# A change to a kernel

A Trainium2 kernel in raw Bass. Each change is traced through the code before it is run; then its result is given, and at the end why.

## The inputs

The reference program's inputs, by name, type and shape:

~~~text
L0_attn_x: float32 [16, 1024, 256]
L0_attn_ln_gamma: float32 [256]
L0_attn_ln_beta: float32 [256]
L0_attn_Wq: float32 [256, 256]
L0_attn_bq: float32 [256]
L0_attn_Wk: float32 [256, 256]
L0_attn_bk: float32 [256]
L0_attn_Wv: float32 [256, 256]
L0_attn_bv: float32 [256]
L0_attn_Wo: float32 [256, 256]
L0_attn_bo: float32 [256]
L0_ffn_combine_weights: float32 [2048, 8]
L0_ffn_top_idx: int32 [512, 8]
L0_ffn_W1: float32 [8, 256, 1024]
L0_ffn_b1: float32 [8, 1024]
L0_ffn_W2: float32 [8, 1024, 256]
L0_ffn_b2: float32 [8, 256]
L0_c: float32 [16, 256]
L0_wmod: float32 [256, 1536]
~~~

## The kernel

This version passes the check below. Parts that the changes do not touch are left out, as marked.

~~~python
from contextlib import ExitStack
import concourse.bass as bass
import numpy as np
from concourse import mybir
F32 = mybir.dt.float32
BF16 = mybir.dt.bfloat16
I32 = mybir.dt.int32
U32 = mybir.dt.uint32
ALU = mybir.AluOpType
ACT = mybir.ActivationFunctionType
AX = mybir.AxisListType
P = 128
HEADS = 16
NG = 4
HG = HEADS // NG
DMA = 16
EPS = 1e-5
NMOD = 7
M_SA, M_CA1, M_A2, M_GA, M_SB, M_CB1, M_GB = range(NMOD)
Q_TERMS = (0, 1, 2, 0, 1, 0)
K_TERMS = (0, 0, 0, 1, 1, 2)
MASKED = -1.0e30
def wait_apart(eng, sem, value):
    eng.wait_ge(sem, value)
    eng.nop(nofuse=True)
def reuse(eng, sem, value):
    if not isinstance(value, int) or value > 0:
        eng.wait_ge(sem, value)
def split3(eng, link, src, hi, rest, mid, lo):
    link(eng.tensor_copy(hi, src))
    link(eng.tensor_tensor(rest, src, hi, ALU.subtract))
    link(eng.tensor_copy(mid, rest))
    return eng.tensor_tensor(lo, rest, mid, ALU.subtract)
def build(nc, a, out):
    x = a["L0_attn_x"]
    B, L, D = x.shape
    DH = D // HEADS
    T = L // P
    KC = D // P
    ROWS = len(Q_TERMS) * DH
    _, E, = a["L0_ffn_combine_weights"].shape
    SEL = a["L0_ffn_combine_weights"].shape[0]
    C = a["L0_ffn_top_idx"].shape[0]
    FF = a["L0_ffn_W1"].shape[2]
    SB = SEL // L
    assert (DH, KC, ROWS) == (16, 2, 96) and L == 1024 and B % 2 == 0 and SEL == SB * L
    mods_d = nc.dram_tensor("mods", [B, NMOD, D], F32, kind="Internal").ap()
    out_bias_d = nc.dram_tensor("out_bias_parts", [B, 3, D], BF16, kind="Internal").ap()
    b2_d = nc.dram_tensor("b2_parts", [3, E * D], BF16, kind="Internal").ap()
    q_d = nc.dram_tensor("q_parts", [B, NG, 3, DH * HG, L], BF16, kind="Internal").ap()
    k_d = nc.dram_tensor("k_parts", [B, NG, 3, DH * HG, L], BF16, kind="Internal").ap()
    v_d = nc.dram_tensor("v_ones", [B, NG, P, T * HG * 2 * DH], F32, kind="Internal").ap()
    max_d = nc.dram_tensor("neg_max", [NG, 3, HG * T, P], BF16, kind="Internal").ap()
    att_d = nc.dram_tensor("att", [B, NG, P, L], F32, kind="Internal").ap()
    rec_d = nc.dram_tensor("rec_sums", [B, HEADS, L], F32, kind="Internal").ap()
    tok_d = nc.dram_tensor("tok_rows", [SEL, D + E], F32, kind="Internal").ap()
    sum_d = nc.dram_tensor("sum_rows", [SEL + P, D], F32, kind="Internal").ap()
    with ExitStack() as outer:
        keep = lambda n, s, d: outer.enter_context(nc.sbuf_tensor(n, s, d))
# ... lines 60 to 65 left out
        ps = outer.enter_context(nc.psum_tensor("ps", [P, 8, 512], F32))
        with ExitStack() as front:
            early = lambda n, s, d: front.enter_context(nc.sbuf_tensor(n, s, d))
# ... lines 69 to 74 left out
            phase1(nc, x, ps, ident, cos_t, sin_t, w_all, bcol, rsx, nmx, mods_d, q_d, k_d, v_d)
        phase2(nc, B, L, ps, ident, mask, q_d, k_d, v_d, max_d, att_d)
        phase3(nc, x, ps, ident, wo, ones3, rsx, nmx, mods_d, out_bias_d, att_d, rec_d, sum_d, out)
        phase4(nc, a, SB, ps, ident, mask, ones3, mods_d, b2_d, tok_d, sum_d, out)
def phase0(nc, a, ps, ident, mask, cos_t, sin_t, w_all, wo, bcol, ones3, mods_d, out_bias_d, b2_d, tok_d):
    B, _, D = mods_d.shape
    KC = D // P
    E = tok_d.shape[1] - D
    DH = D // HEADS
    L = cos_t.shape[1]
    T = L // P
    HALF_DH = DH // 2
    scale = DH ** -0.5
    with ExitStack() as ctx:
        sb = lambda n, s, d: ctx.enter_context(nc.sbuf_tensor(n, s, d))
        sem = lambda n: ctx.enter_context(nc.semaphore(n))
# ... lines 91 to 99 left out
        bvx = sb("bvx", [P, KC, B], F32)
        rope = sb("rope", [P, T, 2 * DH], F32)
        rope_x = sb("rope_x", [P, 2, T, P], F32)
        w_raw_p = sb("w_raw_p", [P, KC, 4, P], F32)
# ... lines 104 to 153 left out
        LOADED = DMA * (len(loads) + len(small))
# ... lines 155 to 170 left out
        def _(act):
            act.wait_ge(loaded, LOADED)
            nc.scalar.activation(e[:, :], c[:, :], ACT.Exp, scale=-1.0).then_inc(exp_done, 1)
            for n, tab in enumerate((cos_t, sin_t)):
                for half in range(2):
                    act.wait_ge(tab_done, 2 * n + half + 1)
                    nc.scalar.copy(tab[:, half * 512:half * 512 + 512], ps[:, 6 + half, :]).then_inc(tab_copied, 1)
# ... lines 178 to 213 left out
        def _(dve):
            n = [0]
            def link(ins):
                n[0] += 1
                ins.then_inc(chain, 1)
                dve.wait_ge(chain, n[0])
# ... lines 220 to 232 left out
            for tab in range(2):
                src = rope[:, :, tab * DH:(tab + 1) * DH:2].rearrange("p t (i o) -> p t i o", o=1)
                for g in range(NG):
                    ins = dve.tensor_copy(rope_x[:, tab, :, 32 * g:32 * g + 32].rearrange("p t (i h) -> p t i h", h=HG),
# ... lines 237 to 275 left out
def phase1(nc, x, ps, ident, cos_t, sin_t, w_all, bcol, rsx, nmx, mods_d, q_d, k_d, v_d):
    B, L, D = x.shape
    T = L // P
    KC = D // P
    NV = HG * 2 * (D // HEADS)
    W = 512
    NP = 4
    STORES = 2 * 2 * NG
    RING = 3
    PS_X, PS_QK, PS_V = 0, 2, 6
    assert L == 2 * W and T == 2 * NP
    with ExitStack() as ctx:
        sb = lambda n, s, d: ctx.enter_context(nc.sbuf_tensor(n, s, d))
        sem = lambda n: ctx.enter_context(nc.semaphore(n))
# ... lines 290 to 324 left out
        def parts(n, part):
            b, pr = n // NP, n % NP
            blk, which = pr // 2, pr % 2
            return stage[:, b % 2, part, 2 * which:2 * which + 2, blk * W:(blk + 1) * W]
        START = -23
        END = B * T + 6
        def batch_at(s, lead):
            b, k = (s + lead) // T, (s + lead) % T
            return (b, k) if 0 <= b < B else (None, None)
        def normed_in(s):
            b, k = batch_at(s, 5)
            if b is not None and k < 7:
                yield ((0, 1), (2, 3), (), (4,), (5,), (6,), (7,))[k], b
        def turned_in(s):
            return normed_in(s - 1)
        @block.sync
        def _(sp):
            def load(b):
                r = b % RING
                if b == RING:
                    sp.wait_ge(first_done, T)
                elif b > RING:
                    sp.wait_ge(h_done, (b - RING) * T)
                sp.dma_start(xin[:, r], x[b].rearrange("(t p) d -> p t d", p=P)).then_inc(x_in[r], DMA)
                sp.dma_start(mods[:, r], mods_d[b, 0:2, :].partition_broadcast(P)) \
                  .then_inc(mod_in[r], DMA)
# ... lines 351 to 374 left out
        def _(dve):
            def take_x(b, k):
                r = b % RING
                if k == 0:
                    dve.wait_ge(x_in[r], (b // RING + 1) * DMA)
                    reuse(dve, agx_done, b)
                for t in (2 * k, 2 * k + 1):
                    ins = dve.bn_stats(stx[:, t, :], xin[:, r, t, :])
                ins.then_inc(stx_done, 1)
            def join_x(b):
                dve.wait_ge(stx_done, 4 * b + 4)
                for t in range(T):
                    ins = dve.bn_aggr(agx[:, b % 2, t, :], stx[:, t, :])
                ins.then_inc(agx_done, 1)
            def invert_x(b):
                dve.wait_ge(sdx_done, b + 1)
                dve.reciprocal(rsx[:, b, :], sd[:, 0, :]).then_inc(rsx_done, 1)
                dve.wait_ge(rsx_done, b + 1)
                dve.scalar_tensor_tensor(nmx[:, b, :], agx[:, b % 2, :, 0], -1.0, rsx[:, b, :], ALU.mult, ALU.mult) \
                   .then_inc(statx, 1)
            def take_h(b, t):
                if t == 0:
                    reuse(dve, agh_done, b)
                if b == 0:
                    dve.wait_ge(h_mul, t + 1)
                    dve.tensor_tensor(h[:, 0, t, :], h[:, 0, t, :], mods[:, 0, M_SA, :], ALU.add).then_inc(first_done, 1)
                    dve.wait_ge(first_done, t + 1)
                else:
                    dve.wait_ge(h_done, (b - 1) * T + t + 1)
                dve.bn_stats(sth[:, t, :], h[:, b % 2, t, :]).then_inc(sth_done, 1)
            def join_h(b):
                dve.wait_ge(sth_done, b * T + T)
                for t in range(T):
                    ins = dve.bn_aggr(agh[:, b % 2, t, :], sth[:, t, :])
                ins.then_inc(agh_done, 1)
            def invert_h(b):
                p = b % 2
                dve.wait_ge(sdh_done, b + 1)
                dve.reciprocal(rsh[:, p, :], sd[:, 1, :]).then_inc(rsh_done, 1)
                dve.wait_ge(rsh_done, b + 1)
                dve.scalar_tensor_tensor(nmh[:, p, :], agh[:, p, :, 0], -1.0, rsh[:, p, :], ALU.mult, ALU.mult) \
                   .then_inc(stath, 1)
            def multiply(n):
                blk, which = n % NP // 2, n % 2
                dve.wait_ge(qk_done, n + 1)
                reuse(dve, rope_done, n)
                at = slice(blk * W, (blk + 1) * W)
                for m, table in ((m1, cos_t), (m2, sin_t)):
                    for e in range(2):
                        c = 2 * which + e
                        ins = dve.scalar_tensor_tensor(m[:, e, :], ps[:, PS_QK + c, :], bcol[:, c:c + 1], table[:, at],
                                                       ALU.add, ALU.mult)
                ins.then_inc(rope_mul, 1)
            def combine(n):
                s = n % 2
                dve.wait_ge(rope_mul, n + 1)
                reuse(dve, rest_done, n - 1)
                dve.tensor_tensor(qr[:, s, 0, :], m1[:, 0, :], m2[:, 1, :], ALU.subtract)
                dve.tensor_tensor(qr[:, s, 1, :], m1[:, 1, :], m2[:, 0, :], ALU.add).then_inc(rope_done, 1)
            def take_rest(n):
                dve.wait_ge(hi_done, n + 1)
                reuse(dve, lo_done, n - 1)
                dve.tensor_tensor(rest[:, n % 2], qr[:, n % 2], parts(n, 0), ALU.subtract).then_inc(rest_done, 1)
# ... lines 438 to 466 left out
        def _(act):
            def root(b, which, ag, ready, done):
                reuse(act, rsh_done if which else rsx_done, b)
                act.wait_ge(ready, b + 1)
                nc.scalar.activation(sd[:, which, :], ag[:, b % 2, :, 1], ACT.Sqrt, bias=eps[:, :]).then_inc(done, 1)
            def first_norm(b, t):
                if t == 0:
                    act.wait_ge(statx, b + 1)
                nc.scalar.activation(xin[:, b % RING, t, :], xin[:, b % RING, t, :], ACT.Identity,
                                     bias=nmx[:, b, t:t + 1], scale=rsx[:, b, t:t + 1]).then_inc(h1_done, 1)
            def second_norm(b, t):
                p = b % 2
                if t == 0:
                    act.wait_ge(stath, b + 1)
                nc.scalar.activation(h[:, p, t, :], h[:, p, t, :], ACT.Identity, bias=nmh[:, p, t:t + 1],
                                     scale=rsh[:, p, t:t + 1]).then_inc(xn_done, 1)
            def copy_x(b, t):
                act.wait_ge(xt_done, b * T + t + 1)
                blk, at = t // 4, t % 4
                if at == 0:
                    reuse(act, v_done, (b - 1) * T + 4 * blk + 4)
                nc.scalar.copy(x_t[:, blk, :, at * P:(at + 1) * P],
                               ps[:, PS_X + t % 2, 0:D].rearrange("p (k n) -> p k n", k=KC)).then_inc(xt_copied, 1)
            def copy_v(b, t):
                p = b % 2
                act.wait_ge(v_done, b * T + t + 1)
                if t == 0:
                    reuse(act, v_stored[p], b // 2 * (DMA * NG))
                dst = v_st[:, p, :, t, :].rearrange("p g (h n) -> p g h n", h=HG)[:, :, :, 0:D // HEADS]
                nc.scalar.copy(dst, ps[:, PS_V + t % 2, 0:D].rearrange("p (g h n) -> p g h n", g=NG, h=HG)) \
                  .then_inc(v_copied, 1)
            def high(n):
                act.wait_ge(rope_done, n + 1)
                b = n // NP
                if n % NP == 0:
                    reuse(act, stage_stored[b % 2], b // 2 * (DMA * STORES))
                nc.scalar.copy(parts(n, 0), qr[:, n % 2]).then_inc(hi_done, 1)
            def middle(n):
                act.wait_ge(rest_done, n + 1)
                nc.scalar.copy(parts(n, 1), rest[:, n % 2]).then_inc(mid_done, 1)
# ... lines 507 to 536 left out
            def modulate(b, t):
                p, r = b % 2, b % RING
                if t == 0:
                    pool.wait_ge(mod_in[r], (b // RING + 1) * DMA)
                reuse(pool, xt_done, (b - 2) * T + t + 1)
                pool.wait_ge(h1_done, b * T + t + 1)
                pool.tensor_tensor(h[:, p, t, :], xin[:, r, t, :], mods[:, r, M_CA1, :], ALU.mult).then_inc(h_mul, 1)
                if b > 0:
                    pool.wait_ge(h_mul, b * T + t + 1)
                    pool.tensor_tensor(h[:, p, t, :], h[:, p, t, :], mods[:, r, M_SA, :], ALU.add).then_inc(h_done, 1)
            def low(n):
                pool.wait_ge(mid_done, n + 1)
                pool.tensor_tensor(parts(n, 2), rest[:, n % 2], parts(n, 1), ALU.subtract).then_inc(lo_done, 1)
            def slot(s):
                b, k = batch_at(s, 16)
                if b is not None:
                    modulate(b, k)
                n = (s - 6) // 2
                if s % 2 == 0 and 0 <= n < B * NP:
                    low(n)
# ... lines 557 to 561 left out
            def turn_x(b, t):
                pe.wait_ge(xn_done, b * T + t + 1)
                reuse(pe, xt_copied, b * T + t - 1)
                for k in range(KC):
                    ins = pe.transpose(ps[:, PS_X + t % 2, k * P:(k + 1) * P], h[:, b % 2, t, k * P:(k + 1) * P], ident[:, :])
                ins.then_inc(xt_done, 1)
            def project(n):
                b, blk, which = n // NP, n % NP // 2, n % 2
                pe.wait_ge(xt_copied, b * T + 4 * blk + 4)
                reuse(pe, rope_mul, n - 1)
                for e in range(2):
                    c = 2 * which + e
                    for k in range(KC):
                        ins = pe.matmul(ps[:, PS_QK + c, :], w_all[:, k, c * P:(c + 1) * P], x_t[:, blk, k, :],
                                        start=(k == 0), stop=(k == KC - 1))
                ins.then_inc(qk_done, 1)
            def values(b, t):
                reuse(pe, v_copied, b * T + t - 1)
                o = ps[:, PS_V + t % 2, 0:D]
                for k in range(KC):
                    ins = pe.matmul(o, x_t[:, t // 4, k, t % 4 * P:t % 4 * P + P], w_all[:, k, 2 * D:3 * D],
                                    start=(k == 0), stop=(k == KC - 1))
                ins.then_inc(v_done, 1)
            def slot(s):
                if s >= 0 and s % 2 == 0:
                    project(s // 2)
                if s >= 0 and s % 2 == 1:
                    for t in (s % T - 1, s % T):
                        values(s // T, t)
                for tiles, b in turned_in(s):
                    for t in tiles:
                        turn_x(b, t)
            for s in range(START, B * T):
                slot(s)
def phase2(nc, B, L, ps, ident, mask, q_d, k_d, v_d, max_d, att_d):
    T = L // P
    DH = q_d.shape[3] // HG
    ROWS = len(Q_TERMS) * DH
    AUG = ROWS + 3
    HALF = L // 2
    PIECES = []
    for c in range(2):
        block = lambda j, at: (j, at, max(j * P, c * HALF), (c + 1) * HALF - max(j * P, c * HALF))
        PIECES += [(c, [block(j, 0)]) for j in range(4 * c + 1)]
        PIECES += [(c, [block(4 * c + 1, 0), block(4 * c + 3, 384)]), (c, [block(4 * c + 2, 0)])]
    diag = lambda piece: piece[1][0][0] >= 4 * piece[0]
    width = lambda piece: sum(w for _, _, _, w in piece[1])
    NPC = len(PIECES)
    NEXP = NPC * HG
    cut = lambda pieces: sum(len(p[1]) for p in pieces if diag(p))
    NSEL = cut(PIECES)
    LAG = 2
    FIRST_HALF = 3
    RING = 5
# ... lines 616 to 618 left out
    SLOTS = [[four(0, 0), four(4, HALF)], pairs(1, 0)]
# ... lines 620 to 626 left out
    TURN = 4
    SLOTS.insert(TURN, None)
    NS = len(SLOTS)
    NR = NS - 1
    real = lambda s: s - (s > TURN)
    FILLS = []
# ... lines 633 to 635 left out
    NLD = 9
    PS_A, PS_B, PS_O = 0, 4, 7
    BANKS = 3
    UNITS = NG
    AHEAD = 2
    with ExitStack() as ctx:
        sb = lambda n, s, d: ctx.enter_context(nc.sbuf_tensor(n, s, d))
        sem = lambda n: ctx.enter_context(nc.semaphore(n))
        many = lambda n, k: [sem(f"{n}{i}") for i in range(k)]
        q = sb("q_rows", [P, UNITS, HG, L], BF16)
        k = sb("k_rows", [P, UNITS, HG, L], BF16)
        v = sb("v_rows", [P, UNITS, T, HG, 2 * DH], F32)
        prob = sb("prob", [P, RING, HG, 512], F32)
        unit_b = sb("unit_b", [P, P], BF16)
# ... lines 650 to 666 left out
        LAST = B - 1
        def unit(b, n):
            return b + n // NG, n % NG, b * NG + n
        def prior(un):
            b, g, u = un
            return (b, g - 1, u - 1) if g else (b - 1, NG - 1, u - 1)
        def bank(g, n):
            return (n + g) % BANKS
        def earlier(u, g, n, per):
            return u * per + (n + 1 - BANKS if g or n else 0)
        assert NEXP % BANKS == 1
        def steps(eng, prologue, step, epilogue=lambda: None):
            prologue()
            for u in range(B * NG):
                step(unit(0, u), unit(0, u + AHEAD) if u + AHEAD < B * NG else None)
            epilogue()
        @block.sync
        def _(sp):
            def load(un):
                b, g, u = un
                row = lambda d, part, n: d[b, g, part:part + n].rearrange("s (d h) t -> (s d) h t", h=HG)
                for dst, src in (
                    (q[0:48, g], row(q_d, 0, 3)), (q[48:80, g], row(q_d, 0, 2)), (q[80:96, g], row(q_d, 0, 1)),
                    (k[0:16, g], row(k_d, 0, 1)), (k[16:32, g], row(k_d, 0, 1)), (k[32:48, g], row(k_d, 0, 1)),
                    (k[48:64, g], row(k_d, 1, 1)), (k[64:80, g], row(k_d, 1, 1)), (k[80:96, g], row(k_d, 2, 1)),
                ):
                    sp.dma_start(dst, src).then_inc(qk_in[g], DMA)
                sp.dma_start(v[:, g].rearrange("p t h n -> p (t h n)"), v_d[b, g]).then_inc(v_in[g], DMA)
            def maxima(un):
                b, g, u = un
                sp.wait_ge(m_parts, u + 1)
                sp.dma_start(max_d[g].rearrange("s r n -> r s n"), m3[:, g % 2]).then_inc(m_saved, DMA)
                sp.wait_ge(m_saved, u * DMA + DMA)
                sp.dma_start(q[ROWS:AUG, g].rearrange("s h t -> s (h t)"), max_d[g].rearrange("s r n -> s (r n)")) \
                  .then_inc(m_in[g], DMA)
            def store(un, c):
                b, g, u = un
                wait_apart(sp, o_copied, u * 2 + c + 1)
                sp.dma_start(att_d[b, g, :, c * HALF:(c + 1) * HALF], o_sb[:, c, :]).then_inc(o_stored[c], DMA)
            def prologue():
                for n in range(UNITS):
                    load(unit(0, n))
                maxima(unit(0, 0))
            def step(un, ahead):
                b, g, u = un
                final = isinstance(b, int) and b == LAST
                if not (isinstance(b, int) and b == 0 and g == 0):
                    was = prior(un)
                    if not (final and g):
                        wait_apart(sp, pv_done, was[2] * NPC + NPC)
                        load(unit(was[0], was[1] + NG))
                    store(was, 1)
                if not (final and g == NG - 1):
                    maxima(unit(b, g + 1))
                store(un, 0)
            def epilogue():
                store(unit(LAST, NG - 1), 1)
                for c in range(2):
                    sp.wait_ge(o_stored[c], B * NG * DMA)
            steps(sp, prologue, step, epilogue)
        @block.gpsimd
        def _(pool):
            def select(un, i):
                b, g, u = un
                wait_apart(pool, exp_done, u * NEXP + (i + 1) * HG)
                for _, at, _, _ in PIECES[i][1]:
                    own = prob[:, (g * NPC + i) % RING, :, at:at + P]
                    pool.affine_select(out=own, in_=own, compare_op=ALU.is_ge, fill=0.0, base=0,
                                       pattern=[[0, HG], [1, P]], channel_multiplier=-1).then_inc(sel_done, 1)
            def parts(un):
                b, g, u = un
                rest = m_rest[:, g % 2, :]
                wait_apart(pool, m_left, u + 1)
                pool.tensor_copy(m3[:, g % 2, 1, :], rest).then_inc(m_mid, 1)
                pool.wait_ge(m_mid, u + 1)
                pool.tensor_tensor(m3[:, g % 2, 2, :], rest, m3[:, g % 2, 1, :], ALU.subtract).then_inc(m_parts, 1)
            def step(un, ahead):
                for i in range(NPC):
                    if diag(PIECES[i]):
                        select(un, i)
                    if i == 3 and ahead is not None:
                        parts(prior(ahead))
                if ahead is None and un[1] == NG - AHEAD:
                    parts(unit(LAST, NG - 1))
            def prologue():
                for g in range(NG):
                    pool.memset(k[ROWS:P, g], 1.0).then_inc(ones_set, 1)
                parts(unit(0, 0))
            steps(pool, prologue, step)
        @block.vector
        def _(dve):
            def finish(un):
                b, g, u = un
                dve.wait_ge(a_free, u * NR + NR)
                late = mx[:, g % 2, :, 4:8]
                dve.tensor_tensor(late, late, mx0[:, g % 2], ALU.max).then_inc(max_done, 1)
            def negate(un):
                b, g, u = un
                hi, src = m3[:, g % 2, 0, :], ps[0:HG * T, PS_A + 2 * (TURN % 2), 0:P]
                dve.wait_ge(turned, u + 1)
                reuse(dve, m_saved, u * DMA - DMA)
                dve.tensor_scalar(hi, src, -1.0, None, ALU.mult).then_inc(m_hi, 1)
                dve.wait_ge(m_hi, u + 1)
                dve.scalar_tensor_tensor(m_rest[:, g % 2, :], src, -1.0, hi, ALU.mult, ALU.subtract).then_inc(m_left, 1)
            def largest(un, s):
                b, g, u = un
                at = PS_A + 2 * (s % 2)
                dve.wait_ge(a_ready, u * NR + real(s) + 1)
                (h, i, col, k0, w), per = SLOTS[s][0][0], len(SLOTS[s][0])
                m = mx[:, g % 2]
                if per == 4:
                    src = ps[:, at:at + 2, :].rearrange("p b (r n) -> p b r n", r=4)
                    dst = m[:, :, 0:8:4].rearrange("p h t -> p t h")
                elif per == 2:
                    src = ps[:, at:at + 2, :].rearrange("p b (r n) -> p (b r) n", r=2)
                    dst = m[:, :, i]
                else:
                    src = ps[:, at:at + 2, 0:w]
                    dst = mx0[:, g % 2, h:h + 2, i - 4] if i >= 4 and k0 == 0 else m[:, h:h + 2, i]
                dve.tensor_reduce(dst, src, AX.X, ALU.max).then_inc(a_free, 1)
            def whole(un, first=False):
                for s in range(NS):
                    if s == 2 and not first:
                        finish(prior(un))
                    if s != TURN:
                        largest(un, s)
                    elif not first:
                        negate(prior(un))
            def prologue():
                for n in range(AHEAD):
                    whole(unit(0, n), first=(n == 0))
            def step(un, ahead):
                if ahead is not None:
                    whole(ahead)
                elif un[1] == NG - AHEAD:
                    final = unit(LAST, NG - 1)
                    finish(final)
                    negate(final)
            dve.tensor_copy(unit_b[:, :], ident[:, :]).then_inc(consts, 1)
            dve.tensor_copy(mask_b[:, :], mask[:, 384:512]).then_inc(consts, 1)
            steps(dve, prologue, step)
        @block.scalar
        def _(act):
            def copy_out(un, c):
                b, g, u = un
                act.wait_ge(pv_done, u * NPC + (FIRST_HALF if c == 0 else NPC))
                reuse(act, o_stored[c], u * DMA)
                nc.scalar.copy(o_sb[:, c, :], ps[:, PS_O, :]).then_inc(o_copied, 1)
            def exp(un, i):
                b, g, u = un
                w = width(PIECES[i])
                for h in range(HG):
                    n = i * HG + h
                    act.wait_ge(b_ready, u * NEXP + n + 1)
                    if h == 0:
                        reuse(act, pv_done, u * NPC + i - RING + 1)
                    src = ps[:, PS_B + bank(g, n), 0:w]
                    nc.scalar.activation(prob[:, (g * NPC + i) % RING, h, 0:w], src, ACT.Exp).then_inc(exp_done, 1)
            def step(un, ahead, first=False):
                for i in range(NPC):
                    if i == LAG and not first:
                        copy_out(prior(un), 1)
                    if i == LAG + FIRST_HALF:
                        copy_out(un, 0)
                    exp(un, i)
            for u in range(B * NG):
                step(unit(0, u), None, first=(u == 0))
            copy_out(unit(LAST, NG - 1), 1)
        @block.tensor
        def _(pe):
            def fill(un, n, first=False):
                b, g, u = un
                s, half = FILLS[n]
                at = PS_A + 2 * (s % 2) + half
                if n == 0:
                    pe.wait_ge(qk_in[g], b * (DMA * NLD) + DMA * NLD)
                if s == TURN:
                    if not first and half == 0:
                        pe.wait_ge(a_free, u * NR + s - 1)
                        turn_max(prior(un))
                    return
                if half == 0 and s - 2 == TURN:
                    reuse(pe, m_left, u)
                elif half == 0:
                    reuse(pe, a_free, u * NR + (real(s - 2) + 1 if s >= 2 else s - 1))
                todo = SLOTS[s][half]
                for r, (h, i, col, k0, w) in enumerate(todo):
                    ins = pe.matmul(ps[:, at, col:col + w], q[0:ROWS, g, h, i * P:(i + 1) * P],
                                    k[0:ROWS, g, h, k0:k0 + w], start=(r == 0), stop=True, skip_group_check=True)
                h, i, col, k0, w = todo[0]
                if k0 + w == (i + 1) * P:
                    per = len(todo)
                    own = ps[:, at, :].rearrange("p (r n) -> p r n", r=per)[:, :, w - P:w]
                    ins = pe.matmul(own, unit_b[:, :], mask_b[:, :].rearrange("p (o n) -> p o n", o=1)
                                    .to_broadcast([P, per, P]), start=False, stop=True, skip_group_check=True)
                if half == 1:
                    ins.then_inc(a_ready, 1)
            def turn_max(un):
                b, g, u = un
                pe.wait_ge(max_done, u + 1)
                pe.transpose(ps[0:HG * T, PS_A + 2 * (TURN % 2), 0:P], mx[:, g % 2].rearrange("p h t -> p (h t)"),
                             ident[:, :]).then_inc(turned, 1)
            def scores_for_exp(un, i, h):
                b, g, u = un
                n = i * HG + h
                if n == 0:
                    pe.wait_ge(m_in[g], b * DMA + DMA)
                reuse(pe, exp_done, earlier(u, g, n, NEXP))
                for j, at, q0, w in PIECES[i][1]:
                    ins = pe.matmul(ps[:, PS_B + bank(g, n), at:at + w], k[0:AUG, g, h, j * P:(j + 1) * P],
                                    q[0:AUG, g, h, q0:q0 + w], start=True, stop=True)
                ins.then_inc(b_ready, 1)
            def weigh(un, i):
                b, g, u = un
                c, blocks = PIECES[i]
                if i == 0:
                    pe.wait_ge(v_in[g], b * DMA + DMA)
                    reuse(pe, o_copied, u * 2)
                if i == FIRST_HALF:
                    pe.wait_ge(o_copied, u * 2 + 1)
                pe.wait_ge(exp_done, u * NEXP + (i + 1) * HG)
                if diag(PIECES[i]):
                    pe.wait_ge(sel_done, u * NSEL + cut(PIECES[:i + 1]))
                for j, at, q0, w in blocks:
                    for h in range(HG):
                        col = q0 - c * HALF
                        ins = pe.matmul(ps[32 * h:32 * h + 32, PS_O, col:col + w], v[:, g, j, h, :],
                                        prob[:, (g * NPC + i) % RING, h, at:at + w],
                                        start=(j == 0), stop=(i in (FIRST_HALF - 1, NPC - 1)), skip_group_check=True)
                ins.then_inc(pv_done, 1)
            def prologue():
                pe.wait_ge(consts, 2)
                for n in range(AHEAD):
                    for f in range(len(FILLS)):
                        fill(unit(0, n), f, first=(n == 0))
                pe.wait_ge(ones_set, NG)
            def step(un, ahead, first=False):
                for i in range(NPC):
                    for h in range(HG):
                        scores_for_exp(un, i, h)
                        n = i * HG + h
                        if ahead is not None and n < len(FILLS):
                            fill(ahead, n)
                        if ahead is None and un[1] == NG - AHEAD and n == 4:
                            pe.wait_ge(a_free, B * NG * NR)
                            turn_max(unit(LAST, NG - 1))
                    if i >= LAG:
                        weigh(un, i - LAG)
                    elif not first:
                        weigh(prior(un), NPC + i - LAG)
            prologue()
            for u in range(B * NG):
                step(unit(0, u), unit(0, u + AHEAD) if u + AHEAD < B * NG else None, first=(u == 0))
            for i in range(NPC - LAG, NPC):
                weigh(unit(LAST, NG - 1), i)
def phase3(nc, x, ps, ident, wo, ones3, rsx, nmx, mods_d, out_bias_d, att_d, rec_d, sum_d, out):
    B, L, D = x.shape
    T = L // P
    KC = D // P
    DH = D // HEADS
    HALF = L // 2
    SB = (sum_d.shape[0] - P) // L
    PS_R, PS_C = 0, 2
    XR, CR = 4, 4
    NQ = 2 * KC
    with ExitStack() as ctx:
        sb = lambda n, s, d: ctx.enter_context(nc.sbuf_tensor(n, s, d))
        sem = lambda n: ctx.enter_context(nc.semaphore(n))
        pair = lambda n: (sem(n + "0"), sem(n + "1"))
        num = sb("num", [P, 2, KC, L], F32)
        den = sb("den", [P, 2, P], F32)
        inv = sb("inv", [P, 2, P], F32)
        rec = sb("rec", [HEADS, 2, L], F32)
        rows = sb("head_rows", [HEADS, HEADS, DH], F32)
        n_t = sb("n_t", [P, 2, KC, L], F32)
        xb = sb("x_b", [P, XR, T, D], F32)
        a2 = sb("a2_b", [P, XR, D], F32)
        res = sb("res_b", [P, 2, T, D], F32)
        gate = sb("gate_b", [P, 2, D], F32)
        ob = sb("ob_b", [3, 2, D], BF16)
        wg = sb("wg", [P, 2, KC, D], F32)
        x2 = sb("x2", [P, 2, T, D], F32)
        num_in, den_in, rec_in, small_in = pair("p3_num_in"), pair("p3_den_in"), pair("p3_rec_in"), pair("p3_small_in")
        x_in = tuple(sem(f"p3_x_in{r}") for r in range(XR))
        inv_done, inv_stored, rows_done = sem("p3_inv"), pair("p3_inv_stored"), sem("p3_rows")
        spread, norm_done, wg_done = sem("p3_spread"), sem("p3_norm"), sem("p3_wg")
        r_norm, r_mul, r_done = sem("p3_r_norm"), sem("p3_r_mul"), sem("p3_r")
        c_done, x2_done = sem("p3_c"), sem("p3_x2")
        stored = pair("p3_stored")
        block = ctx.enter_context(nc.Block())
        @block.sync
        def _(sp):
            def load_den(b):
                reuse(sp, inv_done, b - 1)
                sums = att_d[b].rearrange("g (h n) t -> (g h) n t", n=2 * DH)[:, DH, :]
                sp.dma_start(den[:, b % 2, :], sums.rearrange("h (a c) -> h a c", c=P)).then_inc(den_in[b % 2], DMA)
            def save_inv(b):
                sp.wait_ge(inv_done, b + 1)
                sp.dma_start(rec_d[b].rearrange("h (a c) -> (h a) c", c=P), inv[:, b % 2, :]).then_inc(inv_stored[b % 2], DMA)
            def load_rec(b):
                sp.wait_ge(inv_stored[b % 2], (b // 2 + 1) * DMA)
                reuse(sp, spread, (b - 1) * NQ)
                sp.dma_start(rec[:, b % 2, :], rec_d[b]).then_inc(rec_in[b % 2], DMA)
            def load_num(b):
                reuse(sp, norm_done, (b - 1) * NQ)
                for k in range(KC):
                    for h in range(HEADS // KC):
                        g, at = (k * (HEADS // KC) + h) // HG, h % HG * 2 * DH
                        sp.dma_start(num[h * DH:(h + 1) * DH, b % 2, k, :], att_d[b, g, at:at + DH, :]) \
                          .then_inc(num_in[b % 2], DMA)
            def load_x(b):
                r = b % XR
                reuse(sp, r_done, (b - XR) * T + T)
                sp.dma_start(xb[:, r], x[b].rearrange("(t p) d -> p t d", p=P)).then_inc(x_in[r], DMA)
                sp.dma_start(a2[:, r], mods_d[b, M_A2, :].partition_broadcast(P)).then_inc(x_in[r], DMA)
            def load_small(b):
                reuse(sp, c_done, (b - 1) * T)
                sp.dma_start(gate[:, b % 2], mods_d[b, M_GA, :].partition_broadcast(P)).then_inc(small_in[b % 2], DMA)
                sp.dma_start(ob[:, b % 2], out_bias_d[b]).then_inc(small_in[b % 2], DMA)
            def store(b):
                sp.wait_ge(x2_done, b * T + T)
                dst = sum_d[b * L:(b + 1) * L] if b < SB else out[b]
                sp.dma_start(dst.rearrange("(t p) d -> p t d", p=P), x2[:, b % 2]).then_inc(stored[b % 2], DMA)
            load_den(0)
            load_den(1)
            load_num(0)
            load_small(0)
            save_inv(0)
            load_x(0)
            load_rec(0)
            save_inv(1)
            load_num(1)
            load_rec(1)
            load_small(1)
            load_den(2)
            load_x(1)
            load_x(2)
            for b in range(B):
                if b + 2 < B:
                    save_inv(b + 2)
                if b + 3 < B:
                    load_den(b + 3)
                    load_x(b + 3)
                if b + 2 < B:
                    load_num(b + 2)
                    load_rec(b + 2)
                store(b)
                if b + 2 < B:
                    load_small(b + 2)
            for p in range(2):
                sp.wait_ge(stored[p], DMA * (B // 2))
        @block.vector
        def _(dve):
            def invert(b):
                dve.wait_ge(den_in[b % 2], (b // 2 + 1) * DMA)
                reuse(dve, inv_stored[b % 2], b // 2 * DMA)
                dve.reciprocal(inv[:, b % 2, :], den[:, b % 2, :]).then_inc(inv_done, 1)
            def scale_weights(b):
                p = b % 2
                dve.wait_ge(small_in[p], (b // 2 + 1) * 2 * DMA)
                for k in range(KC):
                    ins = dve.tensor_tensor(wg[:, p, k, :], wo[:, k, :], gate[:, p, :], ALU.mult)
                ins.then_inc(wg_done, 1)
            def normalise(b, q):
                k, half = q % KC, q // KC
                at = slice(half * HALF, (half + 1) * HALF)
                if q == 0:
                    dve.wait_ge(num_in[b % 2], (b // 2 + 1) * HEADS * DMA)
                    reuse(dve, c_done, (b - 1) * T)
                dve.wait_ge(spread, b * NQ + q + 1)
                dve.tensor_tensor(n_t[:, b % 2, k, at], num[:, b % 2, k, at], ps[:, PS_R + q % 2, :], ALU.mult) \
                   .then_inc(norm_done, 1)
            def finish(b, t):
                n = b * T + t
                if t == 0:
                    reuse(dve, stored[b % 2], b // 2 * DMA)
                dve.wait_ge(c_done, n + 1)
                dve.wait_ge(r_done, n + 1)
                dve.tensor_tensor(x2[:, b % 2, t, :], ps[:, PS_C + n % CR, 0:D], res[:, b % 2, t, :], ALU.add) \
                   .then_inc(x2_done, 1)
            dve.tensor_copy(rows[:, :, :], ident[0:HEADS, 0:HEADS].rearrange("p (h o) -> p h o", o=1)
                            .to_broadcast([HEADS, HEADS, DH])).then_inc(rows_done, 1)
            for b in range(2):
                invert(b)
            scale_weights(0)
            for q in range(NQ):
                normalise(0, q)
            for b in range(B):
                if b + 2 < B:
                    invert(b + 2)
                if b + 1 < B:
                    scale_weights(b + 1)
                for t in range(T):
                    finish(b, t)
                    if t % 2 == 1 and b + 1 < B:
                        normalise(b + 1, t // 2)
        @block.scalar
        def _(act):
            def first_norm(b, t):
                p = b % 2
                if t == 0:
                    act.wait_ge(x_in[b % XR], (b // XR + 1) * 2 * DMA)
                reuse(act, x2_done, (b - 2) * T + t + 1)
                nc.scalar.activation(res[:, p, t, :], xb[:, b % XR, t, :], ACT.Identity, bias=nmx[:, b, t:t + 1],
                                     scale=rsx[:, b, t:t + 1]).then_inc(r_norm, 1)
            for b in range(B):
                for t in range(T):
                    first_norm(b, t)
        @block.gpsimd
        def _(pool):
            def residual(b, t):
                p = b % 2
                pool.wait_ge(r_norm, b * T + t + 1)
                if t == 0:
                    pool.wait_ge(x_in[b % XR], (b // XR + 1) * 2 * DMA)
                pool.tensor_tensor(res[:, p, t, :], res[:, p, t, :], a2[:, b % XR, :], ALU.mult).then_inc(r_mul, 1)
                pool.wait_ge(r_mul, b * T + t + 1)
                pool.tensor_tensor(res[:, p, t, :], res[:, p, t, :], xb[:, b % XR, t, :], ALU.add).then_inc(r_done, 1)
            for b in range(B):
                for t in range(T):
                    residual(b, t)
        @block.tensor
        def _(pe):
            def spread_rec(b, q):
                k, half = q % KC, q // KC
                n = b * NQ + q
                if q == 0:
                    pe.wait_ge(rec_in[b % 2], (b // 2 + 1) * DMA)
                reuse(pe, norm_done, n - 1)
                mine = rows[:, k * (HEADS // KC):(k + 1) * (HEADS // KC), :].rearrange("p h n -> p (h n)")
                pe.matmul(ps[:, PS_R + q % 2, :], mine, rec[:, b % 2, half * HALF:(half + 1) * HALF],
                          start=True, stop=True).then_inc(spread, 1)
            def product(b, t):
                n = b * T + t
                if t == 0:
                    pe.wait_ge(wg_done, b + 1)
                if t in (0, T // 2):
                    pe.wait_ge(norm_done, b * NQ + (KC if t == 0 else NQ))
                reuse(pe, x2_done, n - CR + 1)
                o = ps[:, PS_C + n % CR, 0:D]
                pe.matmul(o, ones3[:, :], ob[:, b % 2, :], start=True, stop=False)
                for k in range(KC):
                    ins = pe.matmul(o, n_t[:, b % 2, k, t * P:(t + 1) * P], wg[:, b % 2, k, :], start=False,
                                    stop=(k == KC - 1))
                ins.then_inc(c_done, 1)
            pe.wait_ge(rows_done, 1)
            for q in range(NQ):
                spread_rec(0, q)
            for b in range(B):
                for t in range(T):
                    product(b, t)
                    if t % 2 == 0 and b + 1 < B:
                        spread_rec(b + 1, t // 2)
def phase4(nc, a, SB, ps, ident, mask, ones3, mods_d, b2_d, tok_d, sum_d, out):
    SEL, W = tok_d.shape
    D = mods_d.shape[2]
    E = W - D
    C = a["L0_ffn_top_idx"].shape[0]
    FF = a["L0_ffn_W1"].shape[2]
    KC, CT, FT, NT = D // P, C // P, FF // P, SEL // P
    PER_B = NT // SB
    PS_X, PS_H, PS_Y, PS_S, PS_I = 0, 2, 4, 6, 7
    YR = 8
    assert SB == 2
    with ExitStack() as ctx:
        sb = lambda n, s, d: ctx.enter_context(nc.sbuf_tensor(n, s, d))
        sem = lambda n: ctx.enter_context(nc.semaphore(n))
        pair = lambda n: (sem(n + "0"), sem(n + "1"))
        x2 = sb("x2_all", [P, NT, D], F32)
        h2 = sb("h2", [P, NT, D], F32)
        mods = sb("mods_4", [P, SB, 3, D], F32)
        st = sb("st4", [P, NT, 6], F32)
        ag = sb("ag4", [P, NT, 2], F32)
        eps = sb("eps4", [P, 1], F32)
        sd = sb("sd4", [P, NT], F32)
        rs = sb("rs4", [P, NT], F32)
        idx = sb("idx", [P, CT, E], I32)
        idxf = sb("idxf", [P, E * CT], F32)
        spare = sb("spare", [P, 1], F32)
        b1r = sb("b1r", [E * FT, P], F32)
        b1 = sb("b1", [P, E * FT], F32)
        b2 = sb("b2", [3, E * D], BF16)
        w1 = sb("w1", [P, 2, KC, FF], F32)
        w2 = sb("w2", [P, 2, FT, D], F32)
        gx = sb("gx", [P, 2, CT, W], F32)
        gx_t = sb("gx_t", [P, KC, C], F32)
        hid = sb("hid", [P, FT, C], F32)
        second = sb("second", [P, E * CT], F32)
        first = sb("first", [P, E * CT], F32)
        later = sb("later", [P, P], F32)
        same = sb("same", [P, 2, CT, P], F32)
        twice = sb("twice", [P, CT, P], F32)
        again = sb("again", [P, E * CT], F32)
        away = sb("away", [P, E * CT], F32)
        dest = sb("dest", [P, E * CT], I32)
        gate1 = sb("gate1", [P, 2, D], F32)
        gate = sb("gate4", [P, 2, D], F32)
        y = sb("y", [P, 2, D], F32)
        ys = sb("ys", [P, YR, D], F32)
        loaded, x_in = sem("p4_loaded"), sem("p4_x_in")
        w_in = pair("p4_w_in")
        chain = sem("p4_chain")
        ag_done, sd_done, rs_done = sem("p4_ag"), sem("p4_sd"), sem("p4_rs")
        xn_done, h_mul, v_mul, h_done, h_stored = sem("p4_xn"), sem("p4_h_mul"), sem("p4_v_mul"), sem("p4_h"), sem("p4_h_stored")
        g_in = pair("p4_g_in")
        b1_done, b1_copied = sem("p4_b1"), sem("p4_b1_copied")
        idx_ready = sem("p4_idx_ready")
        gt_done, gt_copied = sem("p4_gt"), sem("p4_gt_copied")
        hid_done, act_done = sem("p4_hid"), sem("p4_act")
        y_done, y_scaled = sem("p4_y"), sem("p4_y_scaled")
        id_done, same_done, twice_done = sem("p4_id"), sem("p4_same"), sem("p4_twice")
        dest_chain, dest_done = sem("p4_dest_chain"), sem("p4_dest")
        gate_mul, gate_done = sem("p4_gate_mul"), sem("p4_gate")
        s_done, s_copied, added = sem("p4_s"), sem("p4_s_copied"), sem("p4_added")
        spare_set, spare_in = sem("p4_spare_set"), sem("p4_spare_in")
        moved = sem("p4_moved")
        block = ctx.enter_context(nc.Block())
        NLOAD = 4 + SB
        BY_DVE = 2 * NT // 3
        @block.sync
        def _(sp):
            sp.dma_start(x2[:, :, :], sum_d[0:SEL].rearrange("(n p) d -> p n d", p=P)).then_inc(x_in, DMA)
            for b in range(SB):
                sp.dma_start(mods[:, b], mods_d[b, M_SB:M_GB + 1, :].partition_broadcast(P)) \
                  .then_inc(loaded, DMA)
            with nc.allow_non_contiguous_dma("a few indices per row"):
                sp.dma_start(idx[:, :, :], a["L0_ffn_top_idx"].rearrange("(c p) e -> p c e", p=P)).then_inc(loaded, DMA)
                sp.dma_start(spare[:, :], a["const_iota"][0:P].rearrange("(p o) -> p o", o=1)).then_inc(loaded, DMA)
            sp.dma_start(b1r[:, :], a["L0_ffn_b1"].rearrange("e (f p) -> (e f) p", p=P)).then_inc(loaded, DMA)
            sp.dma_start(b2[:, :], b2_d).then_inc(loaded, DMA)
            def weights(e):
                if e >= 2:
                    sp.wait_ge(y_done, (e - 1) * CT)
                sp.dma_start(w1[:, e % 2], a["L0_ffn_W1"][e].rearrange("(k p) f -> p k f", p=P)).then_inc(w_in[e % 2], DMA)
                sp.dma_start(w2[:, e % 2], a["L0_ffn_W2"][e].rearrange("(f p) d -> p f d", p=P)).then_inc(w_in[e % 2], DMA)
            for e in range(2):
                weights(e)
            sp.wait_ge(spare_set, 1)
            sp.dma_start(sum_d[SEL:SEL + P], y[:, 0, :]).then_inc(spare_in, DMA)
            sp.wait_ge(h_done, NT)
            sp.dma_start(tok_d[:, 0:D].rearrange("(n p) d -> p n d", p=P), h2[:, :, :]).then_inc(h_stored, DMA)
            for e in range(2, E):
                weights(e)
            sp.wait_ge(added, DMA * E * CT)
            sp.dma_start(out[0:SB].rearrange("b (n p) d -> (b n) (p d)", p=NT),
                         sum_d[0:SEL].rearrange("(n p) d -> n (p d)", p=NT)).then_inc(moved, DMA)
            sp.wait_ge(moved, DMA)
        @block.gpsimd
        def _(pool):
            def gather(e):
                if e >= 2:
                    pool.wait_ge(y_scaled, (e - 1) * CT)
                for c in range(CT):
                    pool.indirect_dma_start(
                        gx[:, e % 2, c, :], None, tok_d,
                        bass.IndirectOffsetOnAxis(ap=idx[:, c, e:e + 1].bitcast(U32), axis=0)).then_inc(g_in[e % 2], DMA)
            def add(e, c):
                n = e * CT + c
                if c == 0:
                    pool.wait_ge(dest_done, e + 1)
                pool.wait_ge(s_copied, n + 1)
                if n:
                    pool.wait_ge(added, DMA * n)
                pool.indirect_dma_start(
                    sum_d, bass.IndirectOffsetOnAxis(ap=dest[:, n:n + 1].bitcast(U32), axis=0),
                    ys[:, n % YR, :], None, compute_op=ALU.add).then_inc(added, DMA)
            pool.memset(y[:, 0, :], 0.0).then_inc(spare_set, 1)
            pool.wait_ge(loaded, DMA * NLOAD)
# ... lines 1235 to 1306 left out
            def gate_rows(n):
                if n >= 2:
                    dve.wait_ge(y_scaled, n - 1)
                dve.tensor_scalar(gate1[:, n % 2, :], mods[:, 1, 2, :], second[:, n:n + 1], None, ALU.mult) \
                   .then_inc(gate_mul, 1)
                dve.wait_ge(gate_mul, n + 1)
                dve.scalar_tensor_tensor(gate[:, n % 2, :], mods[:, 0, 2, :], first[:, n:n + 1], gate1[:, n % 2, :],
                                         ALU.mult, ALU.add).then_inc(gate_done, 1)
# ... lines 1315 to 1338 left out
            def take(n):
                act.wait_ge(s_done, n + 1)
                if n >= YR:
                    act.wait_ge(added, DMA * (n - YR + 1))
                nc.scalar.copy(ys[:, n % YR, :], ps[:, PS_S, 0:D]).then_inc(s_copied, 1)
# ... lines 1344 to 1360 left out
            def turn(e):
                pe.wait_ge(g_in[e % 2], DMA * CT * (e // 2 + 1))
                for c in range(CT):
                    n = e * CT + c
                    if n >= 2:
                        pe.wait_ge(gt_copied, n - 1)
                    for k in range(KC):
                        ins = pe.transpose(ps[:, PS_X + c % 2, k * P:(k + 1) * P], gx[:, e % 2, c, k * P:(k + 1) * P],
                                           ident[:, :])
                    ins.then_inc(gt_done, 1)
            def spread(e):
                if e == 0:
                    pe.wait_ge(idx_ready, 1)
                else:
                    pe.wait_ge(same_done, e)
                for c in range(CT):
                    n = e * CT + c
                    ins = pe.transpose(ps[:, PS_I, c * P:(c + 1) * P], idxf[:, n:n + 1].to_broadcast([P, P]), ident[:, :])
                ins.then_inc(id_done, 1)
            def combine(n):
                pe.wait_ge(y_scaled, n + 1)
                if n == 0:
                    pe.wait_ge(b1_copied, 1)
                else:
                    pe.wait_ge(s_copied, n)
                pe.matmul(ps[:, PS_S, 0:D], same[:, (n // CT) % 2, n % CT, :], y[:, n % 2, :], start=True, stop=True) \
                  .then_inc(s_done, 1)
# ... lines 1388 to 1417 left out
_INS = ['L0_attn_x', 'L0_attn_ln_gamma', 'L0_attn_ln_beta', 'L0_attn_Wq', 'L0_attn_bq', 'L0_attn_Wk', 'L0_attn_bk',
        'L0_attn_Wv', 'L0_attn_bv', 'L0_attn_Wo', 'L0_attn_bo', 'L0_ffn_combine_weights', 'L0_ffn_top_idx',
        'L0_ffn_W1', 'L0_ffn_b1', 'L0_ffn_W2', 'L0_ffn_b2', 'L0_c', 'L0_wmod']
def constants(L, DH, SEL):
    f = np.float32
    rel = np.arange(512)[None, :] - 384 - np.arange(P)[:, None]
    freq = (f(1.0) / f(10000.0) ** (np.arange(0, DH, 2, dtype=f) / f(DH))).astype(f)
    ang = np.arange(L, dtype=f)[:, None] * freq[None, :]
    cos, sin = np.cos(ang).astype(f), np.sin(ang).astype(f)
    table = np.concatenate([np.stack([cos, cos], -1).reshape(L, DH), np.stack([sin, -sin], -1).reshape(L, DH)], 1)
    return {
        "const_ident": np.eye(P, dtype=f),
# ... lines 1430 to 1433 left out
def kernel(**inputs):
# ... lines 1435 to 1442 left out
    B, L, D = arrays['L0_attn_x'].shape
    arrays.update(constants(L, D // HEADS, arrays['L0_ffn_combine_weights'].shape[0]))
    for name, arr in arrays.items():
        aps[name] = nc.dram_tensor(f"in_{name}", arr.shape, _mybir.dt.from_np(arr.dtype), kind="ExternalInput").ap()
    out = nc.dram_tensor("out_0", (B, L, D), _mybir.dt.from_np(_np.dtype("float32")), kind="ExternalOutput").ap()
# ... lines 1448 to 1451 left out
~~~

## The check

Each version is built for the chip and then run in the instruction-level simulator with its race detector on. The run must end, and the outputs must be finite and agree with the reference within bounds. A version can fail by a data race, a semaphore race, a deadlock, NaN or inf, wrong values, a read of memory that it has not written, or a refusal by the build. The simulator fills memory that was never written with NaN and refuses most reads of bytes that still belong to an earlier tile.

## Change 1, to the kernel above

~~~diff
--- before.py
+++ after.py
@@ -970,10 +970,9 @@
             def load_num(b):
                 reuse(sp, norm_done, (b - 1) * NQ)
                 for k in range(KC):
-                    for h in range(HEADS // KC):
-                        g, at = (k * (HEADS // KC) + h) // HG, h % HG * 2 * DH
-                        sp.dma_start(num[h * DH:(h + 1) * DH, b % 2, k, :], att_d[b, g, at:at + DH, :]) \
-                          .then_inc(num_in[b % 2], DMA)
+                    mine = att_d[b, k * NG // KC:(k + 1) * NG // KC].rearrange("g (h n) t -> (g h) n t", n=2 * DH)
+                    sp.dma_start(num[:, b % 2, k, :].rearrange("(h n) t -> h n t", n=DH), mine[:, 0:DH, :]) \
+                      .then_inc(num_in[b % 2], DMA)
             def load_x(b):
                 r = b % XR
                 reuse(sp, r_done, (b - XR) * T + T)
@@ -1031,7 +1030,7 @@
                 k, half = q % KC, q // KC
                 at = slice(half * HALF, (half + 1) * HALF)
                 if q == 0:
-                    dve.wait_ge(num_in[b % 2], (b // 2 + 1) * HEADS * DMA)
+                    dve.wait_ge(num_in[b % 2], (b // 2 + 1) * KC * DMA)
                     reuse(dve, c_done, (b - 1) * T)
                 dve.wait_ge(spread, b * NQ + q + 1)
                 dve.tensor_tensor(n_t[:, b % 2, k, at], num[:, b % 2, k, at], ps[:, PS_R + q % 2, :], ALU.mult) \
~~~

### Trace

1. Hunk by hunk. Hunk one replaces eight per-head DMAs for each `k` in `load_num` by one DMA. Its source is `mine[:, 0:DH, :]` out of `att_d`, its destination `num[:, b % 2, k, :].rearrange("(h n) t -> h n t", n=DH)`, and its semaphore is still `num_in[b % 2]`. Hunk two changes the wait in `normalise` from `HEADS * DMA` per batch to `KC * DMA`.

2. Source indices. `k * NG // KC` with NG=4, KC=2 gives groups 0:2 for k=0 and 2:4 for k=1. In `mine`, n=32, so each group holds 4 heads at a step of 32*1024 elements. The group step is 128*1024, exactly four head steps, so `(g h)` merges into 8 heads, as `load_den` already merges over all groups. The old line for k=1, h=5 gave g=13//4=3, at=1*32=32. The new head 5 of groups 2:4 is group 3, row 32. These are the same bytes, and 0:16 leaves out the denominator rows. The source is right.

3. Shapes. The source is [8, 16, 1024]; the destination is 128 partitions split as [8, 16, 1024]. Element counts agree at 131072 and both last dims are contiguous. Both are fp32, so no cast is asked of the sync queue.

4. Semaphore arithmetic. Each `load_num(b)` now adds 2*16=32 to its parity's semaphore. Batch 0 waits for 32 on `num_in0`, batch 1 for 32 on `num_in1`, batch 2 for 64, and the last batch B-1 (odd) for (B//2)*32. The totals equal everything issued so far on that parity, so the wait needs both DMAs complete. Could an increment of batch b+2 meet batch b's wait? `reuse(sp, norm_done, (b - 1) * NQ)` in `load_num(b+2)` demands (b+1)*4, which means batch b has been normalised, after its own wait. That ordering is untouched.

5. Buffer reuse. For b=2 the write to slot 0 needs `norm_done` 4, all four reads of batch 0. The source was written in phase 2, whose sync queue waits for both `o_stored` totals. Neither suspicion stands.

6. Destination pattern: are its partitions legal? `num` is [128, 2, 2, 1024] fp32, so one partition's row is 4096 elements, 16 KiB. The split gives dims: h with 16 rows by 8, n with one row by 16, t with 1 by 1024. The second dim steps a whole partition. The Trainium skill (DMA: Bandwidth & Descriptors) warns about exactly this form, an SBUF side viewed with a non-leading dim that steps partitions: it builds and runs, but the partition comes from dim 0 only and later steps are applied inside that partition's row. Its exemption is for a destination walked through a shape register; the printed call is a plain `sp.dma_start` with a static pattern.

7. Follow that reading for b=0, k=0. Partitions 0, 16, 32, ..., 112 are addressed. Row n=0 of each head lands correctly. Row n=1 goes to the same partition 16 KiB further on, past the end of `num`; n=15 goes 240 KiB further, beyond the 224 KiB of a trn2 partition. The rows between would overwrite neighbours such as `den` or `rec`, whose accesses are not ordered with this DMA.

8. Who then writes partitions 1..15, 17..31 and so on of `num`? The old slices `num[h * DH:(h + 1) * DH, ...]` had the partition run as dim 0 and covered them. No other printed line writes `num`. The first `normalise(0, 0)` reads `num[:, 0, 0, 0:512]` on all 128 partitions after the semaphore reaches 32. Under this addressing, 120 of those partitions were never filled by this load and hold unwritten bytes or bytes of earlier phases' tensors.

9. Could a flat interpretation save it? If partition and row are decoded from the flat index, h*16+n is the intended partition and everything matches. The skill describes that as not what the chip does. Whether the simulator decodes flat is not shown by a printed line. `load_den` keeps its SBUF side flat as `den[:, b % 2, :]` and splits only DRAM, so it is no precedent.

10. Weighing. Indices, counts and buffer reuse hold. The fault is the SBUF destination with a later dim stepping partitions: an access past the tensor and the partition's end, then a read of `num` bytes that nothing filled. The out-of-range access comes with the first load, before the product can give wrong values. A race with the overwritten neighbours or a builder refusal is possible but ranks lower. The forecast is an out-of-bounds or unwritten access, with doubt left for a flat-decoding simulator.

Verdict before the run: it reads memory that it has not written, or goes out of bounds (chance of passing: 42 in 100).

### Result

The version was refused by the build.

~~~text
AssertionError: Cannot rearrange SBTensorHandle or PSumTensorHandle across different partitions
  line 77, in build: phase3(nc, x, ps, ident, wo, ones3, rsx, nmx, mods_d, out_bias_d, att_d, rec_d, sum_d, out)
  line 957, in phase3: @block.sync
  line 991, in _: load_num(0)
  line 974, in load_num: sp.dma_start(num[:, b % 2, k, :].rearrange("(h n) t -> h n t", n=DH), mine[:, 0:DH, :]) \
~~~

## Trying a fix

Step 6 found it: the message's line 974, reached from `load_num(0)` on line 991, applies `.rearrange("(h n) t -> h n t", n=DH)` to `num`, the `SBTensorHandle`, splitting its 128 partitions into 8 by 16. The build refuses before any DMA runs; only the DRAM side may be split.

~~~diff
--- before.py
+++ after.py
@@ -972,5 +972,5 @@
                 for k in range(KC):
                     mine = att_d[b, k * NG // KC:(k + 1) * NG // KC].rearrange("g (h n) t -> (g h) n t", n=2 * DH)
-                    sp.dma_start(num[:, b % 2, k, :].rearrange("(h n) t -> h n t", n=DH), mine[:, 0:DH, :]) \
+                    sp.dma_start(num[:, b % 2, k, :], mine[:, 0:DH, :]) \
                       .then_inc(num_in[b % 2], DMA)
             def load_x(b):
~~~

`num[:, b % 2, k, :]` keeps its 128 partitions in dim 0 and takes 128*1024 elements; `mine[:, 0:DH, :]` supplies 8*16*1024 in the same order, partition h*16+n. `load_den` already pairs a flat [128, 128] side with a [16, 8, 128] source, so unequal ranks should pass. Two DMAs per batch still give 32, as `normalise` awaits. The small risk is that this gapped source, whose head step is 32 rows, is balanced differently from that one. Chance of passing: 91 in 100.

The patched version passed the check.

The run confirms that a whole `num[:, b % 2, k, :]` pairs with `mine[:, 0:DH, :]` in the check; it was not run on a chip. The patch cures the fault and gives up nothing of the merge. "only the DRAM side may be split" is too wide: `rearrange("p b (r n) -> p b r n", r=4)` splits `ps` along its row. The forecast's 32-row head step is also in `load_den`'s source.

## Why change 1 failed

The deciding rule is the builder's: a `rearrange` of an `SBTensorHandle` or `PSumTensorHandle` may not cross partitions. It comes from the message, and the DMA page's limit, that a static SBUF-side pattern takes its partition from dim 0 only, fits it.

The old code sliced 16 partitions at a time, `num[h * DH:(h + 1) * DH, b % 2, k, :]`, and never split that dimension.

On a chip. The build refuses this version, so no program exists and nothing reaches a chip.

The trace in hindsight. Step 6 found the right operand and rule, then took from the skill's words "builds and runs" that this builder would let the rearrange through. Steps 7, 8 and 10 followed that into an access past the row and ranked a refusal lower. The message disagrees with "builds and runs" for a pattern made by `rearrange` on an SBUF tensor; the page's remark stands for patterns that reach the chip.

Step 9 weighed only how the simulator decodes the pattern and never asked whether the `rearrange` call itself is legal. The printed code gave a hint: every printed `rearrange` of an SBUF or PSUM operand, such as `v[:, g].rearrange("p t h n -> p (t h n)")`, keeps the partition dimension whole. Step 9 was right that `load_den` is no precedent for a split SBUF side; its flat SBUF side against a split DRAM source is the form that the patched version uses. The arithmetic of steps 2, 4 and 5 holds, and the patched version relies on it.

To carry over. When several per-partition-block DMAs are merged into one, check that no `rearrange` of an `SBTensorHandle` works across partitions, as one that splits the partition dimension does, since the builder refuses it; put that split on the DRAM side and check that both sides name the same elements in the same order.
